# A change to a kernel

A Trainium2 kernel in raw Bass. Each change is traced through the code before it is run; then its result is given, and at the end why.

## The inputs

From the reference program:

~~~python
kernel_name = 'mk_hybrid_d1_jaxref_r4_d22c1f'
~~~

The reference program's inputs, by name, type and shape:

~~~text
L0_attn_a_x: float32 [4, 2048, 256]
L0_attn_a_W_q: float32 [256, 256]
L0_attn_a_W_k: float32 [256, 256]
L0_attn_a_W_v: float32 [256, 256]
L0_attn_a_W_o: float32 [256, 256]
L0_attn_a_b_o: float32 [256]
L0_attn_b_time_decay: float32 [256]
L0_attn_b_time_mix_k: float32 [256]
L0_attn_b_time_mix_v: float32 [256]
L0_attn_b_time_mix_r: float32 [256]
L0_attn_b_Wk: float32 [256, 256]
L0_attn_b_Wv: float32 [256, 256]
L0_attn_b_Wr: float32 [256, 256]
L0_attn_b_Wo: float32 [256, 256]
L0_ffn_W_exp: float32 [256, 1024]
L0_ffn_b_exp: float32 [1024]
L0_ffn_up_weights: float32 [10, 512, 2, 2]
L0_ffn_up_bias: float32 [1024]
L0_ffn_down_weights: float32 [10, 512, 2, 2]
L0_ffn_W_con: float32 [1024, 256]
L0_ffn_b_con: float32 [256]
L0_ffn_down_bias: float32 [256]
~~~

## The kernel

This version passes the check below. Parts that the changes do not touch are left out, as marked.

~~~python
from contextlib import ExitStack
import concourse.bass as bass
# ... lines 3 to 8 stand in the diff
P = 128
BATCH, SEQ, D = 4, 2048, 256
HEADS, HD = 16, 16
HID = 1024
STAGES = 10
CT = D // P
HT = HID // P
BLK = 512
TT = BLK // P
BPS = SEQ // BLK
NBLK = BATCH * BPS
# ... lines 20 to 31 left out
class Steps:
    LEAD = 38
    RING = 3
    PBUF = 8
    def __init__(self):
# ... lines 37 to 39 left out
        self.first = {}
# ... lines 41 to 43 left out
        for g in range(GROUPS):
            self.first[g] = len(self.tiles)
            for r in range(2 * g + 1):
                kind = "full" if r < 2 * g else "diag"
# ... lines 48 to 53 left out
                late = 2 + (kind == "diag")
# ... lines 55 to 100 left out
    def add(self, kind, step, what):
        self.plan.setdefault(kind, []).append((step, what))
    def due(self, kind, step, u, before=True, after=True):
# ... lines 104 to 109 left out
    def ring_due(self, step, u):
        s = step % self.n
        end = (self.ring_of_step + [len(self.ring)])[s + 1]
        for at in range(self.ring_of_step[s], end):
            rel, kind, number = self.ring[at]
# ... lines 115 to 117 left out
    def before(self, at, v):
        rel = self.ring[at][0]
        for back in range(self.RING, 4 * self.RING):
            lap, place = divmod(at - back, len(self.ring))
            other, kind, number = self.ring[place]
# ... lines 123 to 128 left out
    def banks_due(self, step, u, after=True):
# ... lines 130 to 134 left out
ST = Steps()
def wait(eng, sem, value):
    if isinstance(value, int) and value <= 0:
        return
    eng.wait_ge(sem, value)
# ... lines 140 to 145 left out
def consts_phase(nc, k, w):
    with ExitStack() as ctx:
        sb = lambda n, s, d=F32: ctx.enter_context(nc.sbuf_tensor(n, s, d))
        ps = lambda n, s, d=F32: ctx.enter_context(nc.psum_tensor(n, s, d))
        sem = lambda n: ctx.enter_context(nc.semaphore(n))
# ... lines 151 to 154 left out
        low = [sb(f"low{i}", [P, HID]) for i in range(2)]
        low_up = sb("low_up", [P, HID])
        low_down = sb("low_down", [P, HID])
        product = sb("product", [P, 2, HID])
        exp_rows = sb("exp_rows", [P, CT, HID])
        exp_cols = sb("exp_cols", [P, HT, D + 1])
        up_x = [sb(f"up_x{i}", [P, HT, D + 1]) for i in range(2)]
        down_x = [sb(f"down_x{i}", [P, HT, D + 1]) for i in range(2)]
        scaled = sb("scaled", [P, HT, D + 1])
        up_bias = sb("up_bias_cols", [P, HT])
# ... lines 165 to 170 stand in the diff
        square_loaded = sem("c_square_loaded")
        rows_loaded = sem("c_rows_loaded")
# ... lines 173 to 191 left out
        down_applied = sem("c_down_applied")
        down_copied = sem("c_down_copied")
# ... lines 194 to 199 stand in the diff
        def pair(stage, n):
            s = 2 ** (stage - LOW)
# ... lines 202 to 204 left out
        def _(sp):
# ... lines 206 to 221 left out
            for i, m in enumerate((w.b_o, w.b_con, w.down_bias)):
                sp.dma_start(rows[:, i], m.rearrange("(o n) -> o n", o=1)).then_inc(rows_loaded, 16)
            sp.dma_start(k.w_o[:], w.W_o.rearrange("(t p) n -> p t n", p=P)).then_inc(small_loaded, 16)
            for i, m in enumerate((w.time_decay, w.time_mix_v, w.time_mix_r)):
                sp.dma_start(k.channel[:, i, :], m.rearrange("(t p) -> p t", p=P),
                             allow_slow_non_contiguous=True).then_inc(small_loaded, 16)
# ... lines 228 to 233 stand in the diff
            pool.wait_ge(ident_step, 1)
            pool.affine_select(out=k.ident[:], in_=k.ident[:], compare_op=ALU.not_equal, fill=1.0, base=0,
# ... lines 236 to 248 left out
            pool.tensor_tensor(rows[:, 1], rows[:, 1], rows[:, 2], ALU.add).then_inc(rows_added, 1)
# ... lines 250 to 254 left out
        def _(dve):
            count = [0]
            def high_stages(which, x, stages, base):
                for m, stage in enumerate(stages):
                    src, dst = x[m % 2], x[(m + 1) % 2]
                    for n in range(PAIRS):
                        a, b = pair(stage, n)
                        for r, out in enumerate((a, b)):
# ... lines 263 to 265 left out
                            dve.scalar_tensor_tensor(
                                dst[:, out, 0:wide], src[:, b, 0:wide],
                                high_w[:, which, stage - LOW, n, rc:rc + 1], scaled[:, 2 * n + r, 0:wide],
                                ALU.mult, ALU.add).then_inc(high_done, 1)
                    dve.wait_ge(high_done, base + (m + 1) * PAIRS * 2)
            def low_stages(which, out):
# ... lines 272 to 275 left out
                for m in range(LOW):
# ... lines 277 to 290 left out
                    for c in range(2):
                        part = weights[:, :, c] if which == 0 else weights[:, c]
                        half = v[:, c].unsqueeze(1).broadcast_to(shape)
                        dve.tensor_tensor(product[:, c].rearrange("p (r b s) -> p r b s", r=2, s=s), part, half,
                                          ALU.mult).then_inc(low_step, 1)
                        count[0] += 1
                    dve.wait_ge(low_step, count[0])
                    dve.tensor_tensor(o, product[:, 0].rearrange("p (r b s) -> p r b s", r=2, s=s),
                                      product[:, 1].rearrange("p (r b s) -> p r b s", r=2, s=s),
                                      ALU.add).then_inc(low_stage, 1)
# ... lines 301 to 307 left out
            dve.tensor_tensor(k.hidden_bias[:], up_x[HIGH % 2][:, :, D], up_bias[:], ALU.add).then_inc(bias_ready, 1)
            dve.wait_ge(bias_ready, 1)
        @block.scalar
        def _(act):
# ... lines 312 to 315 left out
            for m, stage in enumerate(range(STAGES - 1, LOW - 1, -1)):
                if m:
                    act.wait_ge(high_done, m * PAIRS * 2)
                for n in range(PAIRS):
                    a, _ = pair(stage, n)
# ... lines 321 to 323 left out
            for t in range(2):
                act.wait_ge(turned, t + 1)
                act.activation(exp_cols[:, 4 * t:4 * t + 4, 0:D],
                               bank[:, 2 * t:2 * t + 2, :].rearrange("p b (t n) -> p (b t) n", n=D),
                               ACT.Copy).then_inc(exp_copied, 1)
# ... lines 329 to 333 left out
            act.activation(k.w_vo[:], bank[:, 6].rearrange("p (a n) -> p a n", a=CT), ACT.Copy).then_inc(vo_copied, 1)
            act.wait_ge(small_loaded, 5 * 16)
            act.activation(k.channel[:, 3, :], k.channel[:, 0, :], ACT.Exp).then_inc(k.setup_done, 1)
            act.wait_ge(k.setup_done, 1)
            act.activation(k.channel[:, 4, :], k.channel[:, 3, :], ACT.Exp, scale=-1.0).then_inc(k.setup_done, 1)
            for t in range(HT):
                act.wait_ge(applied, t + 1)
                act.activation(up_x[0][:, t], bank[:, t, 0:D + 1], ACT.Copy).then_inc(up_copied, 1)
            for m, stage in enumerate(range(LOW, STAGES)):
                act.wait_ge(up_copied, HT)
# ... lines 344 to 347 left out
                for n in range(PAIRS):
                    a, _ = pair(stage, n)
                    for r in range(2):
                        act.activation(scaled[:, 2 * n + r], up_x[m % 2][:, a], ACT.Copy,
# ... lines 352 to 362 stand in the diff
        @block.tensor
        def _(pe):
            pe.wait_ge(ident_step, 2)
            pe.wait_ge(exp_loaded, 2 * 16)
            for t in range(HT):
                for c in range(CT):
                    ins = pe.transpose(bank[:, t // 2, (t % 2) * D + c * P:(t % 2) * D + (c + 1) * P],
# ... lines 370 to 393 left out
            pe.wait_ge(up_copied, HT)
# ... lines 395 to 405 left out
def project_phase(nc, k, w):
    with ExitStack() as ctx:
        sb = lambda n, s, d=F32: ctx.enter_context(nc.sbuf_tensor(n, s, d))
        sem = lambda n: ctx.enter_context(nc.semaphore(n))
# ... lines 410 to 412 left out
        x_in = sb("a_x", [P, 2, TT, D])
# ... lines 414 to 421 left out
        p_turn = ctx.enter_context(nc.psum_tensor("a_turn", [P, CT, BLK], F32))
        p_qk = ctx.enter_context(nc.psum_tensor("a_qk", [P, 2 * CT, BLK], F32))
        p_v = ctx.enter_context(nc.psum_tensor("a_v", [P, TT, D], F32))
        x_loaded = [sem(f"a_x_loaded{i}") for i in range(2)]
        stat_step = sem("a_stat_step")
        stats_done = sem("a_stats_done")
        eps_added = sem("a_eps_added")
        rstd_done = sem("a_rstd_done")
        xn_done = sem("a_xn_done")
# ... lines 431 to 439 left out
        stored = [sem(f"a_stored{i}") for i in range(2)]
# ... lines 441 to 450 left out
        def is_last(b, j):
            return isinstance(b, int) and (b, j) == (BATCH - 1, BPS - 1)
        @block.sync
        def _(sp):
# ... lines 455 to 458 left out
            def store(b, j):
# ... lines 460 to 467 left out
                for m in range(2 * CT):
                    dst = k.q_parts if m < CT else k.k_parts
                    sp.dma_start(dst[b * CT + m % CT, :, :, j * BLK:(j + 1) * BLK].rearrange("i r s -> r i s"),
                                 part[:, z, :, m, :]).then_inc(stored[z], 16)
            def load(b, j):
                t = b * BPS + j
                wait(sp, xn_done, TT * (t - 1))
# ... lines 475 to 483 stand in the diff
                    else:
                        store(b - 1, BPS - 1)
            sequences(sp, body)
            store(BATCH - 1, BPS - 1)
            for z in range(2):
# ... lines 489 to 495 stand in the diff
                apart(pool)
# ... lines 497 to 504 stand in the diff
                for m in range(2 * CT):
# ... lines 506 to 513 stand in the diff
                t = b * BPS + j
                z = j % 2
                wait(dve, x_loaded[z], 16 * (b * (BPS // 2) + j // 2 + 1))
                for a in range(TT):
                    dve.bn_stats(stats[:, z, a], x_in[:, z, a]).then_inc(stat_step, 1)
                wait(dve, stat_step, TT * (t + 1))
                wait(dve, rstd_done, t - 1)
                apart(dve)
                for a in range(TT):
                    dve.bn_aggr(mean_var[:, z, a], stats[:, z, a]).then_inc(stats_done, 1)
                wait(dve, stats_done, TT * (t + 1))
                wait(dve, rstd_done, t + 1)
                wait(dve, turned, t - 1)
                for a in range(TT):
                    dve.tensor_scalar(xn[:, z, a], x_in[:, z, a], mean_var[:, z, a, 0:1], rstd[:, z, a:a + 1],
                                      ALU.subtract, ALU.mult).then_inc(xn_done, 1)
            def split(b, j):
                t = b * BPS + j
                z = j % 2
                for m in range(2 * CT):
                    wait(dve, part1, 4 * t + m + 1)
                    wait(dve, part3, 4 * (t - 2) + m + 1) if not (isinstance(t, int) and t < 2) else None
                    dve.tensor_tensor(rest[:, z, m], p_qk[:, m], part[:, z, 0, m], ALU.subtract)\
                        .then_inc(rest_done, 1)
                for m in range(2 * CT):
                    wait(dve, rest_done, 4 * t + m + 1)
                    if m == 0 and not (isinstance(t, int) and t < 2):
# ... lines 541 to 550 stand in the diff
            def turn(b, j):
# ... lines 552 to 555 left out
                for c in range(CT):
                    act.activation(xt[:, z, c], p_turn[:, c], ACT.Copy).then_inc(xt_done, 1)
            def body(b, j):
                t = b * BPS + j
                z = j % 2
                if not is_last(b, j):
                    turn(b, j + 1) if j + 1 < BPS else turn(b + 1, 0)
                for m in range(2 * CT):
                    wait(act, qk_done, 4 * t + m + 1)
                    if m == 0 and not (isinstance(t, int) and t < 2):
                        wait(act, stored[z], 16 * 2 * CT * (b * (BPS // 2) + j // 2))
                    act.activation(part[:, z, 0, m], p_qk[:, m], ACT.Copy).then_inc(part1, 1)
                wait(act, v_done, t + 1)
                for g in range(HG):
                    act.activation(
                        k.v_all[:, b * HG + g, TT * j:TT * j + TT, :] if isinstance(b, int) else
                        k.v_all[:, bass.ds(b * HG + g, 1), TT * j:TT * j + TT, :].rearrange("p u t d -> p (u t) d"),
                        p_v[:, :, g * GH * HD:(g + 1) * GH * HD], ACT.Copy).then_inc(v_copied, 1)
# ... lines 574 to 576 left out
        def _(pe):
            def turn(b, j):
                t = b * BPS + j
                z = j % 2
                wait(pe, xn_done, TT * (t + 1))
# ... lines 582 to 587 left out
            def body(b, j):
                t = b * BPS + j
                z = j % 2
                if not is_last(b, j):
                    turn(b, j + 1) if j + 1 < BPS else turn(b + 1, 0)
                wait(pe, xt_done, CT * (t + 1))
                for m in range(2 * CT):
                    wait(pe, rest_done, 4 * (t - 1) + m + 1) if not (isinstance(t, int) and t < 1) else None
                    for c in range(CT):
                        ins = pe.matmul(p_qk[:, m], w_qk[:, c, m * P:(m + 1) * P], xt[:, z, c],
                                        start=(c == 0), stop=(c == CT - 1))
                    ins.then_inc(qk_done, 1)
                wait(pe, v_copied, HG * t)
                for a in range(TT):
                    for c in range(CT):
                        ins = pe.matmul(p_v[:, a], xt[:, z, c, a * P:(a + 1) * P], w_v[:, c],
                                        start=(c == 0), stop=(c == CT - 1))
                ins.then_inc(v_done, 1)
# ... lines 606 to 608 left out
def attention_phase(nc, k):
    with ExitStack() as ctx:
        sb = lambda n, s, d=F32: ctx.enter_context(nc.sbuf_tensor(n, s, d))
        ps = lambda n, s, d=F32: ctx.enter_context(nc.psum_tensor(n, s, d))
        sem = lambda n: ctx.enter_context(nc.semaphore(n))
# ... lines 614 to 667 left out
        def _(sp):
            def load(u, z):
                wait(sp, score_ready, N * (u - 1))
                apart(sp)
                wait(sp, bank_ready, 2 * N * (u - 1))
                apart(sp)
                for i in range(len(Q_PART)):
                    for dst, src, p in ((q_op, k.q_parts, Q_PART[i]), (k_op, k.k_parts, K_PART[i])):
                        sp.dma_start(dst[z][i * HD:(i + 1) * HD, :, :],
                                     src[u // 2, p, z * GH * HD:(z + 1) * GH * HD]
                                     .rearrange("(h r) s -> r h s", r=HD)).then_inc(loaded[z], 16)
            load(0, 0)
            def step(u, z, s, before, after):
# ... lines 681 to 697 left out
        def _(pool):
# ... lines 699 to 724 left out
            def step(u, z, s, before, after):
                for v, rel in ST.due("values", s, u, False, after):
                    values(v, (z + rel) % 2)
                if 0 <= s < N and ST.tiles[s][0] != "full":
                    kind = ST.tiles[s][0]
# ... lines 730 to 753 left out
        def _(dve):
            def bank_max(v, j, bank):
                g, pieces = ST.banks[j]
                wait(dve, bank_ready, 2 * N * v + j + 1)
                if len(pieces) == 1:
                    h, qb, key, n, _ = pieces[0]
# ... lines 760 to 787 left out
            def step(u, z, s, before, after):
                for v, _, kind, number, at in ST.ring_due(s, u):
                    bank = p_r[:, at % ST.RING]
# ... lines 791 to 799 left out
        def _(act):
            def step(u, z, s, before, after):
# ... lines 802 to 817 left out
        def _(pe):
            pe.wait_ge(ones_made, 5)
            def scores_for_max(v, y, j, bank):
                g, pieces = ST.banks[j]
# ... lines 822 to 834 left out
            def scores(u, z, s):
                kind, g, h, kb = ST.tiles[s]
# ... lines 837 to 857 left out
            def values_product(v, y, g, kind, kb, half, first, rounds, masked):
# ... lines 859 to 873 left out
                if half == 0:
                    if kind == "diag":
                        wait(pe, prob_masked, ST.masked * v + masked)
                    else:
                        wait(pe, prob_ready, N * v + first + GH)
# ... lines 879 to 895 left out
            def turn_shift(v, y, g, bank):
                wait(pe, split_step, 4 * (G * v + g + 1))
                pe.transpose(bank[:, 0:P // 2].bitcast(BF16), shift_cols[:], k.ident_b[:]).then_inc(shift_turned, 1)
            def into_ring(v, rel, z, kind, number, at):
# ... lines 900 to 906 left out
                bank = p_r[:, at % ST.RING]
                {"bank": scores_for_max, "shift": turn_shift, "ctx": turn_ctx}[kind](v, (z + rel) % 2, number, bank)
            def step(u, z, s, before, after):
# ... lines 910 to 914 left out
                for v, rel, *what in ST.due("pv", s, u, before, after):
                    values_product(v, (z + rel) % 2, *what)
                for v, rel, *entry in entries[1:]:
                    into_ring(v, rel, z, *entry)
# ... lines 919 to 941 stand in the diff
        rstd = sb("rstd", [P, 2, TT])
        p_turn = ps("turn", [P, CT, BLK])
# ... lines 944 to 975 stand in the diff
        out_tiles = w.out.rearrange(tiles, n=BPS, p=P)
        LAST = (BATCH - 1, BPS - 1)
        def sequences(eng, body):
            for j in range(BPS):
                body(0, j)
            with eng.Fori(1, BATCH - 1) as b:
                for j in range(BPS):
                    body(b, j)
            for j in range(BPS):
                body(BATCH - 1, j)
        def following(b, j):
            if isinstance(b, int) and (b, j) == LAST:
                return None
            return (b, j + 1) if j + 1 < BPS else (b + 1, 0)
        def resident(t):
# ... lines 991 to 1001 stand in the diff
                wait(sp, turn_a, t - 1)
                apart(sp)
                for g in range(HG):
                    sp.dma_start(side[:, z, :, g * GH * HD:(g + 1) * GH * HD],
                                 k.ctx[b * HG + g, j * BLK:(j + 1) * BLK, :].rearrange("(a p) c -> p a c", p=P))\
                        .then_inc(x_loaded[z], 16)
            def store(b, j):
# ... lines 1009 to 1012 left out
                sp.dma_start(out_tiles[t], side[:, z]).then_inc(stored[z], 16)
            if first:
                sequences(sp, load)
            else:
                sequences(sp, store)
                for z in range(2):
                    sp.wait_ge(stored[z], 16 * NBLK // 2)
        @block.gpsimd
        def _(pool):
            def inverse_std(i, t):
                wait(pool, stats_done[i], TT * (t + 1))
                apart(pool)
                pool.tensor_scalar(var_eps[:, i], mean_var[:, i, :, 1], EPS, None, ALU.add).then_inc(eps_added[i], 1)
                wait(pool, eps_added[i], t + 1)
                pool.tensor_tensor(rstd[:, i], var_eps[:, i], k.minus_half[:], ALU.pow).then_inc(rstd_done[i], 1)
            def body(b, j):
                t = b * BPS + j
                z = j % 2
                if first:
                    wait(pool, x_loaded[z], 16 * (1 + HG) * (b * (BPS // 2) + j // 2 + 1))
                    for a in range(TT):
                        ins = pool.tensor_tensor(x_in[:, z, a], x_in[:, z, a], k.row_bias[:, 0], ALU.add)
                    ins.then_inc(biased, 1)
                else:
                    inverse_std(0, t)
                inverse_std(1, t)
                wait(pool, x_ready, t - 1)
                for a in range(TT):
                    ins = pool.tensor_tensor(x_bias[:, z, a], x_mid[:, z, a], k.row_bias[:, 1], ALU.add)
                ins.then_inc(bias_done, 1)
            sequences(pool, body)
        @block.vector
        def _(dve):
            def norm(i, x, out, t, out_free, out_value):
                for a in range(TT):
                    dve.bn_stats(stats[:, i, a], x[:, a]).then_inc(stat_step[i], 1)
                wait(dve, stat_step[i], TT * (t + 1))
                wait(dve, rstd_done[i], t)
                apart(dve)
                for a in range(TT):
                    dve.bn_aggr(mean_var[:, i, a], stats[:, i, a]).then_inc(stats_done[i], 1)
                wait(dve, stats_done[i], TT * (t + 1))
                wait(dve, rstd_done[i], t + 1)
                wait(dve, out_free, out_value)
                for a in range(TT):
# ... lines 1058 to 1084 stand in the diff
                wait(dve, w_ready, t + 1)
                wait(dve, bias_done, t - 1)
                if first:
                    wait(dve, biased, t + 1)
                    for a in range(2):
                        ins = dve.tensor_tensor(x_mid[:, z, 2 * a:2 * a + 2], p_w[:, 2 * a:2 * a + 2],
                                                x_in[:, z, 2 * a:2 * a + 2], ALU.add)
                    ins.then_inc(w_read, 1)
# ... lines 1093 to 1105 stand in the diff
                else:
                    wait(dve, mid_ready, t + 1)
                norm(1, x_mid[:, z], xn, t, turn_b, t)
# ... lines 1109 to 1115 stand in the diff
                wait(dve, y_ready, t + 1)
                wait(dve, bias_done, t + 1)
                if not first and not (isinstance(t, int) and t < 2):
                    wait(dve, stored[z], 16 * (b * (BPS // 2) + j // 2))
                out = resident(t) if first else side[:, z]
                for a in range(2):
                    ins = dve.tensor_tensor(out[:, 2 * a:2 * a + 2], p_y[:, 2 * a:2 * a + 2],
                                            x_bias[:, z, 2 * a:2 * a + 2], ALU.add)
# ... lines 1124 to 1141 stand in the diff
        def _(act):
            def copy_a(b, j):
                t = b * BPS + j
                wait(act, turn_a, t + 1)
                if first:
                    wait(act, w_ready, t)
                else:
                    wait(act, diffed, CT * t)
                for c in range(CT):
                    ins = act.activation(a_t[:, c], p_turn[:, c], ACT.Copy)
                ins.then_inc(copied_a, 1)
            def copy_b(b, j):
                t = b * BPS + j
# ... lines 1155 to 1178 stand in the diff
                gelus(b, j, 0, 2)
                if after:
                    copy_a(*after)
                gelus(b, j, 2, 6)
                if after:
                    gate_of(*after)
                gelus(b, j, 6, HT)
                if after:
                    copy_b(*after)
            sequences(act, body)
        @block.tensor
        def _(pe):
            def turns_a(b, j):
                t = b * BPS + j
                z = j % 2
                if first:
# ... lines 1195 to 1205 stand in the diff
                t = b * BPS + j
                wait(pe, xn_done[1], t + 1)
                wait(pe, copied_a, t + 1)
                for c in range(CT):
                    for a in range(TT):
                        ins = pe.transpose(p_turn[:, c, a * P:(a + 1) * P], xn[:, a, c * P:(c + 1) * P], k.ident[:])
# ... lines 1212 to 1216 left out
                                        start=(c == 0), stop=(c == CT - 1))
                return ins
# ... lines 1219 to 1225 stand in the diff
                t = b * BPS + j
                if first:
                    wait(pe, copied_a, t + 1)
                    wait(pe, w_read, t)
# ... lines 1230 to 1255 stand in the diff
            gate_product(0, 0)
            layer_product(0, 0)
            turns_b(0, 0)
            def body(b, j):
                after = following(b, j)
                up(b, j, 0, 2)
                if after:
                    turns_a(*after)
                up(b, j, 2, 6)
                if after:
                    gate_product(*after)
# ... lines 1267 to 1282 stand in the diff
        k.ident_b = sb("ident_b", [P, P], BF16)
        k.causal = sb("causal", [P, P], BF16)
        k.minus_half = sb("minus_half", [P, TT])
        k.row_bias = sb("row_bias", [P, 2, D])
        k.hidden_bias = sb("hidden_bias", [P, HT])
        k.channel = sb("channel", [P, 5, CT])
# ... lines 1289 to 1304 stand in the diff
        "L0_attn_a_W_o": "W_o", "L0_attn_a_b_o": "b_o", "L0_attn_b_time_decay": "time_decay",
        "L0_attn_b_time_mix_k": "time_mix_k", "L0_attn_b_time_mix_v": "time_mix_v",
# ... lines 1307 to 1327 left out
~~~

## The check

Each version is built for the chip and then run in the instruction-level simulator with its race detector on. The run must end, and the outputs must be finite and agree with the reference within bounds. A version can fail by a data race, a semaphore race, a deadlock, NaN or inf, wrong values, a read of memory that it has not written, or a refusal by the build. The simulator fills memory that was never written with NaN and refuses most reads of bytes that still belong to an earlier tile.

## Change 1, to the kernel above

~~~diff
--- before.py
+++ after.py
@@ -3,6 +3,7 @@
 from concourse import mybir
 F32 = mybir.dt.float32
 BF16 = mybir.dt.bfloat16
+F32R = mybir.dt.float32r
 ALU = mybir.AluOpType
 ACT = mybir.ActivationFunctionType
 AX = mybir.AxisListType
@@ -165,6 +166,8 @@
         square = sb("square_weights", [P, 3, CT, D])
         wo_t = sb("wo_turned", [P, CT, D])
         rows = sb("bias_rows", [1, 3, D])
+        up_matrix = sb("up_matrix", [P, CT, HID])
+        down_matrix = sb("down_matrix", [P, HT, D])
         bank = ps("c_bank", [P, 8, 512])
         con_loaded = sem("c_con_loaded")
         exp_loaded = sem("c_exp_loaded")
@@ -194,6 +197,7 @@
         bias_ready = sem("c_bias_ready")
         up_turned = sem("c_up_turned")
         matrix_copied = sem("c_matrix_copied")
+        matrix_stored = sem("c_matrix_stored")
         block = ctx.enter_context(nc.Block())
         PAIRS = HT // 2
         HIGH_OPS = HIGH * PAIRS * 2
@@ -228,6 +232,13 @@
             sp.dma_start(up_bias[:], w.up_bias.rearrange("(t p) -> p t", p=P),
                          allow_slow_non_contiguous=True).then_inc(small_loaded, 16)
             sp.wait_ge(small_loaded, 5 * 16)
+            for t in range(4):
+                sp.wait_ge(down_copied, t + 1)
+                sp.dma_start(k.down_dram[:, 2 * t:2 * t + 2], down_matrix[:, 2 * t:2 * t + 2]).then_inc(matrix_stored, 16)
+            for c in range(CT):
+                sp.wait_ge(matrix_copied, c + 1)
+                sp.dma_start(k.up_dram[:, c], up_matrix[:, c]).then_inc(matrix_stored, 16)
+            sp.wait_ge(matrix_stored, 16 * (4 + CT))
         @block.gpsimd
         def _(pool):
             pool.memset(k.ident[:], 0.0).then_inc(ident_step, 1)
@@ -352,11 +363,11 @@
                                        scale=high_w[:, 0, stage - LOW, n, 2 * r:2 * r + 1]).then_inc(high_scaled, 1)
             for t in range(4):
                 act.wait_ge(down_applied, t + 1)
-                act.activation(k.down_matrix[:, 2 * t:2 * t + 2], bank[:, t].rearrange("p (t n) -> p t n", n=D),
+                act.activation(down_matrix[:, 2 * t:2 * t + 2], bank[:, t].rearrange("p (t n) -> p t n", n=D),
                                ACT.Copy).then_inc(down_copied, 1)
             for c in range(CT):
                 act.wait_ge(up_turned, c + 1)
-                act.activation(k.up_matrix[:, c], bank[:, 4 + 2 * c:6 + 2 * c].rearrange("p b n -> p (b n)"),
+                act.activation(up_matrix[:, c], bank[:, 4 + 2 * c:6 + 2 * c].rearrange("p b n -> p (b n)"),
                                ACT.Copy).then_inc(matrix_copied, 1)
             act.wait_ge(matrix_copied, CT)
             act.wait_ge(down_copied, 4)
@@ -475,9 +486,10 @@
                 apart(sp)
                 sp.dma_start(x_in[:, j % 2], x_tiles[t]).then_inc(x_loaded[j % 2], 16)
             load(0, 0)
+            load(0, 1)
             def body(b, j):
-                if not is_last(b, j):
-                    load(b, j + 1) if j + 1 < BPS else load(b + 1, 0)
+                if not (isinstance(b, int) and b == BATCH - 1 and j >= BPS - 2):
+                    load(b, j + 2) if j + 2 < BPS else load(b + 1, j + 2 - BPS)
                 if not (isinstance(b, int) and (b, j) == (0, 0)):
                     if j:
                         store(b, j - 1)
@@ -489,7 +501,7 @@
                 sp.wait_ge(stored[z], 16 * 2 * CT * NBLK // 2)
         @block.gpsimd
         def _(pool):
-            def body(b, j):
+            def inverse_std(b, j):
                 t = b * BPS + j
                 z = j % 2
                 wait(pool, stats_done, TT * (t + 1))
@@ -497,8 +509,6 @@
                 pool.tensor_scalar(var_eps[:, z], mean_var[:, z, :, 1], EPS, None, ALU.add).then_inc(eps_added, 1)
                 wait(pool, eps_added, t + 1)
                 pool.tensor_tensor(rstd[:, z], var_eps[:, z], k.minus_half[:], ALU.pow).then_inc(rstd_done, 1)
-                if not (isinstance(b, int) and (b, j) == (0, 0)):
-                    split(b, j - 1) if j else split(b - 1, BPS - 1)
             def split(b, j):
                 t = b * BPS + j
                 z = j % 2
@@ -506,8 +516,13 @@
                     wait(pool, part2, 4 * t + m + 1)
                     pool.tensor_tensor(part[:, z, 2, m], rest[:, z, m], part[:, z, 1, m], ALU.subtract)\
                         .then_inc(part3, 1)
+            inverse_std(0, 0)
+            inverse_std(0, 1)
+            def body(b, j):
+                split(b, j)
+                if not (isinstance(b, int) and b == BATCH - 1 and j >= BPS - 2):
+                    inverse_std(b, j + 2) if j + 2 < BPS else inverse_std(b + 1, j + 2 - BPS)
             sequences(pool, body)
-            split(BATCH - 1, BPS - 1)
         @block.vector
         def _(dve):
             def norm(b, j):
@@ -541,10 +556,11 @@
                         wait(dve, stored[z], 16 * 2 * CT * (b * (BPS // 2) + j // 2))
                     dve.tensor_copy(part[:, z, 1, m], rest[:, z, m]).then_inc(part2, 1)
             norm(0, 0)
+            norm(0, 1)
             def body(b, j):
-                if not is_last(b, j):
-                    norm(b, j + 1) if j + 1 < BPS else norm(b + 1, 0)
                 split(b, j)
+                if not (isinstance(b, int) and b == BATCH - 1 and j >= BPS - 2):
+                    norm(b, j + 2) if j + 2 < BPS else norm(b + 1, j + 2 - BPS)
             sequences(dve, body)
         @block.scalar
         def _(act):
@@ -919,23 +935,27 @@
             units(pe, step)
 def block_pass(nc, k, w, first):
     name = "d" if first else "e"
+    norms = (1,) if first else (0, 1)
+    RAW = 4
     with ExitStack() as ctx:
         sb = lambda n, s, d=F32: ctx.enter_context(nc.sbuf_tensor(f"{name}_{n}", s, d))
         ps = lambda n, s, d=F32: ctx.enter_context(nc.psum_tensor(f"{name}_{n}", s, d))
         sem = lambda n: ctx.enter_context(nc.semaphore(f"{name}_{n}"))
-        x_in = sb("x_in", [P, 2, TT, D])
+        x_in = sb("x_in", [P, 2 if first else 1, TT, D])
         side = sb("side", [P, 2, TT, D])
         a_t = sb("a_t", [P, CT, BLK])
-        state = sb("state", [P, CT, 1 + BLK])
-        diff = sb("diff", [P, CT, BLK])
-        v_in = sb("v_in", [P, CT, BLK])
-        r_in = sb("r_in", [P, CT, BLK])
-        gate = sb("gate", [P, TT, D])
+        if not first:
+            state = sb("state", [P, CT, 1 + BLK])
+            diff = sb("diff", [P, CT, BLK])
+            gate = diff[:].rearrange("p c n -> p (c n)").rearrange("p (a n) -> p a n", a=TT)
+            v_in = sb("v_in", [P, CT, BLK])
+            r_in = sb("r_in", [P, CT, BLK])
         x_mid = sb("x_mid", [P, 2, TT, D])
         x_bias = sb("x_bias", [P, 2, TT, D])
         xn = sb("xn", [P, TT, D])
-        x_t = sb("x_t", [P, CT, BLK])
-        hidden = sb("hidden", [P, HT, BLK])
+        x_t = [sb(f"x_t{i}", [P, CT, BLK], F32R) for i in range(2)]
+        hidden = [sb(f"hidden{i}", [P, HT, BLK], F32R) for i in range(2)]
+        gelu = sb("gelu", [P, RAW, BLK])
         stats = sb("stats", [P, 2, TT, 6])
         mean_var = sb("mean_var", [P, 2, TT, 2])
         var_eps = sb("var_eps", [P, 2, TT])
@@ -944,32 +964,40 @@
         p_h = ps("h", [P, 2, BLK])
         p_y = ps("y", [P, TT, D])
         p_w = ps("w", [P, TT, D])
-        x_loaded = [sem(f"x_loaded{i}") for i in range(2)]
-        biased = sem("biased")
         turn_a = sem("turn_a")
         copied_a = sem("copied_a")
         turn_b = sem("turn_b")
         copied_b = sem("copied_b")
         h_ready = sem("h_ready")
-        h_done = sem("h_done")
-        r_ready = sem("r_ready")
-        gate_done = sem("gate_done")
+        low_b = sem("low_b")
+        gelu_done = sem("gelu_done")
+        h_high = sem("h_high")
+        h_low = sem("h_low")
         w_ready = sem("w_ready")
         w_read = sem("w_read")
-        mid_ready = sem("mid_ready")
         bias_done = sem("bias_done")
         y_ready = sem("y_ready")
         x_ready = sem("x_ready")
-        stat_step = [sem(f"stat_step{i}") for i in range(2)]
-        stats_done = [sem(f"stats_done{i}") for i in range(2)]
-        eps_added = [sem(f"eps_added{i}") for i in range(2)]
-        rstd_done = [sem(f"rstd_done{i}") for i in range(2)]
-        xn_done = [sem(f"xn_done{i}") for i in range(2)]
-        carried = sem("carried")
-        summed = sem("summed")
-        diffed = sem("diffed")
-        mixed = sem("mixed")
-        stored = [sem(f"stored{i}") for i in range(2)]
+        stat_step = {i: sem(f"stat_step{i}") for i in norms}
+        stats_done = {i: sem(f"stats_done{i}") for i in norms}
+        eps_added = {i: sem(f"eps_added{i}") for i in norms}
+        rstd_done = {i: sem(f"rstd_done{i}") for i in norms}
+        xn_done = {i: sem(f"xn_done{i}") for i in norms}
+        if first:
+            biased = sem("biased")
+            weights_loaded = [sem(f"weights_loaded{i}") for i in range(4)]
+            weights_high = sem("weights_high")
+            weights_low = sem("weights_low")
+            x_loaded = [sem(f"x_loaded{i}") for i in range(2)]
+        else:
+            r_ready = sem("r_ready")
+            gate_done = sem("gate_done")
+            mid_ready = sem("mid_ready")
+            carried = sem("carried")
+            summed = sem("summed")
+            diffed = sem("diffed")
+            mixed = sem("mixed")
+            stored = [sem(f"stored{i}") for i in range(2)]
         block = ctx.enter_context(nc.Block())
         tiles = "b (n j p) c -> (b n) p j c"
         x_tiles = w.x.rearrange(tiles, n=BPS, p=P)
@@ -991,11 +1019,24 @@
             if isinstance(t, int):
                 return k.x_all[:, t]
             return k.x_all[:, bass.ds(t, 1)].rearrange("p u a n -> p (u a) n")
+        pieces = []
+        for i in range(4):
+            h = i % 2
+            raw = k.x_all[:, NBLK // 2 + i].rearrange("p a n -> p (a n)")
+            if i < 2:
+                pieces.append((k.up_dram[:, h], raw, *[x[:, h] for x in k.up_half]))
+            else:
+                four = slice(h * HT // 2, (h + 1) * HT // 2)
+                pieces.append((k.down_dram[:, four], raw.rearrange("p (t n) -> p t n", n=D),
+                               *[x[:, four] for x in k.down_half]))
         @block.sync
         def _(sp):
             def load(b, j):
                 t = b * BPS + j
                 z = j % 2
+                if (t if isinstance(t, int) else 0) == 1:
+                    for i, (dram, raw, _, _) in enumerate(pieces):
+                        sp.dma_start(raw, dram).then_inc(weights_loaded[i], 16)
                 wait(sp, w_read, t - 1)
                 apart(sp)
                 sp.dma_start(x_in[:, z], x_tiles[t]).then_inc(x_loaded[z], 16)
@@ -1058,27 +1099,46 @@
                     ins = dve.tensor_scalar(out[:, a], x[:, a], mean_var[:, i, a, 0:1], rstd[:, i, a:a + 1],
                                             ALU.subtract, ALU.mult)
                 ins.then_inc(xn_done[i], 1)
-            def decay_sum(b, j):
-                t = b * BPS + j
-                wait(dve, copied_a, t + 1)
-                if j == 0:
-                    dve.memset(state[:, :, 0:1], 0.0).then_inc(carried, 1)
+            def decay_sum(b, j, step):
+                t = b * BPS + j
+                if step == 0:
+                    wait(dve, copied_a, t + 1)
+                    if j == 0:
+                        dve.memset(state[:, :, 0:1], 0.0).then_inc(carried, 1)
+                    else:
+                        dve.tensor_copy(state[:, :, 0:1], state[:, :, BLK:BLK + 1]).then_inc(carried, 1)
+                    wait(dve, carried, t + 1)
+                    for c in range(CT):
+                        dve.tensor_tensor_scan(state[:, c, 1:BLK + 1],
+                                               k.channel[:, 4, c:c + 1].broadcast_to([P, BLK]), a_t[:, c],
+                                               state[:, c, 0:1], ALU.mult, ALU.add).then_inc(summed, 1)
+                elif step == 1:
+                    wait(dve, summed, CT * (t + 1))
+                    for c in range(CT):
+                        dve.tensor_tensor(diff[:, c], a_t[:, c], state[:, c, 0:BLK], ALU.subtract)\
+                            .then_inc(diffed, 1)
                 else:
-                    dve.tensor_copy(state[:, :, 0:1], state[:, :, BLK:BLK + 1]).then_inc(carried, 1)
-                wait(dve, carried, t + 1)
-                for c in range(CT):
-                    dve.tensor_tensor_scan(state[:, c, 1:BLK + 1], k.channel[:, 4, c:c + 1].broadcast_to([P, BLK]),
-                                           a_t[:, c], state[:, c, 0:1], ALU.mult, ALU.add).then_inc(summed, 1)
-                wait(dve, summed, CT * (t + 1))
-                for c in range(CT):
-                    dve.tensor_tensor(diff[:, c], a_t[:, c], state[:, c, 0:BLK], ALU.subtract).then_inc(diffed, 1)
-                wait(dve, diffed, CT * (t + 1))
-                wait(dve, w_ready, t)
-                for c in range(CT):
-                    for m, out in ((2, r_in), (1, v_in)):
+                    m, out = ((2, r_in), (1, v_in))[step - 2]
+                    wait(dve, diffed, CT * (t + 1))
+                    wait(dve, w_ready, t)
+                    for c in range(CT):
                         ins = dve.scalar_tensor_tensor(out[:, c], diff[:, c], k.channel[:, m, c:c + 1],
                                                        state[:, c, 0:BLK], ALU.mult, ALU.add)
-                ins.then_inc(mixed, 1)
+                    ins.then_inc(mixed, 1)
+            def low_half_of_matrices():
+                for i, (_, raw, high, low) in enumerate(pieces):
+                    wait(dve, weights_high, i + 1)
+                    dve.tensor_tensor(low, raw, high, ALU.subtract).then_inc(weights_low, 1)
+            def low_half_of_turned(b, j):
+                t = b * BPS + j
+                for c in range(CT):
+                    wait(dve, copied_b, CT * t + c + 1)
+                    dve.tensor_tensor(x_t[1][:, c], p_turn[:, c], x_t[0][:, c], ALU.subtract).then_inc(low_b, 1)
+            def low_half_of_hidden(b, j, m):
+                t = b * BPS + j
+                wait(dve, h_high, HT * t + m + 1)
+                dve.tensor_tensor(hidden[1][:, m], gelu[:, m % RAW], hidden[0][:, m], ALU.subtract)\
+                    .then_inc(h_low, 1)
             def front(b, j):
                 t = b * BPS + j
                 z = j % 2
@@ -1093,13 +1153,11 @@
                 else:
                     wait(dve, gate_done, t + 1)
                     for a in range(2):
-                        ins = dve.tensor_tensor(diff[:].rearrange("p c n -> p (c n)")[:, a * BLK:(a + 1) * BLK],
-                                                p_w[:, 2 * a:2 * a + 2].rearrange("p a n -> p (a n)"),
-                                                gate[:, 2 * a:2 * a + 2].rearrange("p a n -> p (a n)"), ALU.mult)
+                        ins = dve.tensor_tensor(gate[:, 2 * a:2 * a + 2], p_w[:, 2 * a:2 * a + 2],
+                                                gate[:, 2 * a:2 * a + 2], ALU.mult)
                     ins.then_inc(w_read, 1)
                     wait(dve, w_read, t + 1)
-                    ins = dve.tensor_tensor(x_mid[:, z], diff[:].rearrange("p c n -> p (c n)")
-                                            .rearrange("p (a n) -> p a n", a=TT), resident(t), ALU.add)
+                    ins = dve.tensor_tensor(x_mid[:, z], gate, resident(t), ALU.add)
                 ins.then_inc(mid_ready, 1) if not first else None
                 if first:
                     wait(dve, w_read, t + 1)
@@ -1109,7 +1167,7 @@
             def norm_front(b, j):
                 if not first:
                     t = b * BPS + j
-                    norm(0, resident(t), x_in[:, j % 2], t, turn_a, t - 1)
+                    norm(0, resident(t), x_in[:, 0], t, turn_a, t)
             def back(b, j):
                 t = b * BPS + j
                 z = j % 2
@@ -1124,18 +1182,24 @@
                 ins.then_inc(x_ready, 1)
             norm_front(0, 0)
             if not first:
-                decay_sum(0, 0)
+                for step in range(4):
+                    decay_sum(0, 0, step)
             front(0, 0)
-            if not first:
-                norm_front(0, 1)
+            if first:
+                low_half_of_matrices()
+            norm_front(0, 1)
+            low_half_of_turned(0, 0)
             def body(b, j):
                 after = following(b, j)
+                for m in range(HT):
+                    low_half_of_hidden(b, j, m)
+                    if after and not first and 1 <= m < 5:
+                        decay_sum(*after, m - 1)
                 if after:
-                    if not first:
-                        decay_sum(*after)
                     front(*after)
-                    if not first and following(*after):
+                    if following(*after):
                         norm_front(*following(*after))
+                    low_half_of_turned(*after)
                 back(b, j)
             sequences(dve, body)
         @block.scalar
@@ -1155,24 +1219,35 @@
                 wait(act, turn_b, t + 1)
                 wait(act, h_ready, HT * t)
                 for c in range(CT):
-                    ins = act.activation(x_t[:, c], p_turn[:, c], ACT.Copy)
-                ins.then_inc(copied_b, 1)
+                    act.activation(x_t[0][:, c], p_turn[:, c], ACT.Copy).then_inc(copied_b, 1)
             def gate_of(b, j):
                 if not first:
                     t = b * BPS + j
                     wait(act, r_ready, t + 1)
+                    wait(act, mixed, 2 * t + 2)
                     wait(act, w_read, t)
                     for a in range(2):
                         ins = act.activation(gate[:, 2 * a:2 * a + 2], p_w[:, 2 * a:2 * a + 2], ACT.Sigmoid)
                     ins.then_inc(gate_done, 1)
             def gelus(b, j, lo, hi):
                 t = b * BPS + j
-                for m in range(lo, hi):
-                    wait(act, h_ready, HT * t + m + 1)
-                    act.activation(hidden[:, m], p_h[:, m % 2], ACT.Gelu, bias=k.hidden_bias[:, m:m + 1])\
-                        .then_inc(h_done, 1)
+                for m in range(lo, hi + (hi == HT)):
+                    if m < HT:
+                        wait(act, h_ready, HT * t + m + 1)
+                        wait(act, h_low, HT * t + m + 1 - RAW)
+                        act.activation(gelu[:, m % RAW], p_h[:, m % 2], ACT.Gelu,
+                                       bias=k.hidden_bias[:, m:m + 1]).then_inc(gelu_done, 1)
+                    if m > 0:
+                        wait(act, gelu_done, HT * t + m)
+                        act.activation(hidden[0][:, m - 1], gelu[:, (m - 1) % RAW], ACT.Copy).then_inc(h_high, 1)
+            def high_half_of_matrices():
+                for i, (_, raw, high, _) in enumerate(pieces):
+                    wait(act, weights_loaded[i], 16)
+                    act.activation(high, raw, ACT.Copy).then_inc(weights_high, 1)
             copy_a(0, 0)
             gate_of(0, 0)
+            if first:
+                high_half_of_matrices()
             copy_b(0, 0)
             def body(b, j):
                 after = following(b, j)
@@ -1195,11 +1270,11 @@
                     wait(pe, x_loaded[z], 16 * (1 + HG) * (b * (BPS // 2) + j // 2 + 1))
                 else:
                     wait(pe, xn_done[0], t + 1)
-                wait(pe, copied_b, t)
+                wait(pe, low_b, CT * t)
                 source = side if first else x_in
                 for c in range(CT):
                     for a in range(TT):
-                        ins = pe.transpose(p_turn[:, c, a * P:(a + 1) * P], source[:, z, a, c * P:(c + 1) * P],
+                        ins = pe.transpose(p_turn[:, c, a * P:(a + 1) * P], source[:, z if first else 0, a, c * P:(c + 1) * P],
                                            k.ident[:])
                 ins.then_inc(turn_a, 1)
             def turns_b(b, j):
@@ -1219,7 +1294,7 @@
             def gate_product(b, j):
                 if not first:
                     t = b * BPS + j
-                    wait(pe, mixed, t + 1)
+                    wait(pe, mixed, 2 * t + 1)
                     wait(pe, w_read, t)
                     rows_product(p_w, r_in, k.w_r).then_inc(r_ready, 1)
             def layer_product(b, j):
@@ -1230,26 +1305,32 @@
                     rows_product(p_w, a_t, k.w_o).then_inc(w_ready, 1)
                 else:
                     wait(pe, gate_done, t + 1)
+                    wait(pe, mixed, 2 * t + 2)
                     rows_product(p_w, v_in, k.w_vo).then_inc(w_ready, 1)
+            HALVES = ((0, 0), (0, 1), (1, 0))
             def up(b, j, lo, hi):
                 t = b * BPS + j
                 if lo == 0:
-                    wait(pe, copied_b, t + 1)
+                    wait(pe, low_b, CT * (t + 1))
+                    if first and not (isinstance(t, int) and t > 0):
+                        wait(pe, weights_low, 4)
                 for m in range(lo, hi):
-                    wait(pe, h_done, HT * t + m - 1)
+                    wait(pe, gelu_done, HT * t + m - 1)
                     for c in range(CT):
-                        ins = pe.matmul(p_h[:, m % 2], k.up_matrix[:, c, m * P:(m + 1) * P], x_t[:, c],
-                                        start=(c == 0), stop=(c == CT - 1))
+                        for l, r in HALVES:
+                            ins = pe.matmul(p_h[:, m % 2], k.up_half[l][:, c, m * P:(m + 1) * P], x_t[r][:, c],
+                                            start=(c == 0 and l + r == 0), stop=(c == CT - 1 and l == 1))
                     ins.then_inc(h_ready, 1)
             def down(b, j, lo, hi):
                 t = b * BPS + j
                 if lo == 0:
-                    wait(pe, h_done, HT * (t + 1))
+                    wait(pe, h_low, HT * (t + 1))
                     wait(pe, x_ready, t)
                 for a in range(lo, hi):
                     for m in range(HT):
-                        ins = pe.matmul(p_y[:, a], hidden[:, m, a * P:(a + 1) * P], k.down_matrix[:, m],
-                                        start=(m == 0), stop=(m == HT - 1))
+                        for l, r in HALVES:
+                            ins = pe.matmul(p_y[:, a], hidden[l][:, m, a * P:(a + 1) * P], k.down_half[r][:, m],
+                                            start=(m == 0 and l + r == 0), stop=(m == HT - 1 and l == 1))
                 if hi == TT:
                     ins.then_inc(y_ready, 1)
             turns_a(0, 0)
@@ -1267,16 +1348,18 @@
                 up(b, j, 6, HT)
                 if after:
                     layer_product(*after)
-                down(b, j, 0, 2)
+                down(b, j, 0, TT - 1)
                 if after:
                     turns_b(*after)
-                down(b, j, 2, TT)
+                down(b, j, TT - 1, TT)
             sequences(pe, body)
 def hybrid_block(nc, w):
     k = Shared()
     k.q_parts = nc.dram_tensor("q_parts", (UNITS // 2, 3, P, SEQ), BF16, kind="Internal").ap()
     k.k_parts = nc.dram_tensor("k_parts", (UNITS // 2, 3, P, SEQ), BF16, kind="Internal").ap()
     k.ctx = nc.dram_tensor("ctx", (UNITS, SEQ, GH * HD), F32, kind="Internal").ap()
+    k.up_dram = nc.dram_tensor("up_matrix_dram", (P, CT, HID), F32, kind="Internal").ap()
+    k.down_dram = nc.dram_tensor("down_matrix_dram", (P, HT, D), F32, kind="Internal").ap()
     with ExitStack() as ctx:
         sb = lambda n, s, d=F32: ctx.enter_context(nc.sbuf_tensor(n, s, d))
         k.ident = sb("ident", [P, P])
@@ -1289,16 +1372,16 @@
         k.w_o = sb("w_o", [P, CT, D])
         k.w_r = sb("w_r", [P, CT, D])
         k.w_vo = sb("w_vo", [P, CT, D])
-        k.up_matrix = sb("up_matrix", [P, CT, HID])
-        k.down_matrix = sb("down_matrix", [P, HT, D])
         k.setup_done = ctx.enter_context(nc.semaphore("setup_done"))
         consts_phase(nc, k, w)
         with nc.sbuf_tensor("v_all", [P, UNITS, KB, GH * HD], F32) as v_all:
             k.v_all = v_all
             project_phase(nc, k, w)
             attention_phase(nc, k)
-        with nc.sbuf_tensor("x_all", [P, NBLK, TT, D], F32) as x_all:
-            k.x_all = x_all
+        with ExitStack() as late:
+            k.x_all = late.enter_context(nc.sbuf_tensor("x_all", [P, NBLK, TT, D], F32))
+            k.up_half = [late.enter_context(nc.sbuf_tensor(f"up_half{i}", [P, CT, HID], F32R)) for i in range(2)]
+            k.down_half = [late.enter_context(nc.sbuf_tensor(f"down_half{i}", [P, HT, D], F32R)) for i in range(2)]
             block_pass(nc, k, w, True)
             block_pass(nc, k, w, False)
 _INS = {"L0_attn_a_x": "x", "L0_attn_a_W_q": "W_q", "L0_attn_a_W_k": "W_k", "L0_attn_a_W_v": "W_v",
~~~

### Trace

**Step 1. Hunks in order.**
- `F32R` dtype is added.
- consts_phase: local `up_matrix` and `down_matrix`, semaphore `matrix_stored`; SP stores both to `k.up_dram` and `k.down_dram`; the ACT copies are retargeted.
- project_phase: load, norm and inverse_std run two blocks ahead; pool `split` is un-delayed.
- block_pass buffers: `x_in` has one slot in the second pass, `gate` aliases `diff`, `x_t`, `hidden` (pairs, F32R) and `gelu` (4 slots) are new; semaphores become conditional.
- `pieces` stages weights through `x_all[8..11]`.
- DVE: decay_sum comes in four steps, low halves are added, and order changes. ACT: gelu and high copy. PE: three products each, `low_b`, `mixed` counts, and down split 3+1.
- hybrid_block: DRAM tensors, `up_half`, `down_half`.

**Step 2. Space, second pass, bytes per partition.** Shared: 512+256+256+16+2048+32+40+3·2048 = 9304. `x_all` is 16·4·256·4 = 65536. The halves take 4·8192 = 32768. Pass buffers: x_in 4096, side 8192, a_t 4096, state 4104, diff, v_in and r_in 12288, x_mid and x_bias 16384, xn 4096, x_t 8192, hidden 32768, gelu 8192, small 320, making 102728. The total is 210336. The Trainium skill's SBUF page puts the usable part near 208 KiB, so about 2,500 bytes remain. The first pass needs less: x_in grows by 4096 but state, diff, v_in and r_in (16392) go. In consts, 16384 moves from shared to local, so its sum is unchanged.

**Step 3. Weights through DRAM.** SP waits `down_copied, t + 1` and `matrix_copied, c + 1` before each DMA, then `matrix_stored, 16 * (4 + CT)` = 96 for all six. The write has landed before the later phase reads. In block_pass the loads are issued once, at t=1, each with its own semaphore waited at 16. ACT waits that, DVE waits `weights_high, i + 1`, and PE waits `weights_low, 4`. Could DVE's `back` overwrite the staging? Slot 8 is written at t=8 on DVE, behind `wait(dve, y_ready, t + 1)`, which PE raises after its `wait(pe, weights_low, 4)`, so DVE's own reads are covered, and ACT's reads precede weights_high. Closed. Shapes: [P,1024] against [P,1024], [P,4,256] against [P,4,256].

**Step 4. Project phase.** `load(t+2)` waits `xn_done, TT * (t+1)`, meaning norm(t) is finished with x_in[z]. DVE norm(t+2) needs rstd t+3 from pool inverse_std(t+2), which follows pool split(t), fed by DVE split(t) just before it. It also waits `turned` at t+1, so PE has turned block t; PE turn(t) belongs to body(t-1). SP's store(t-2) precedes load(t+2) and needs only split(t-2). ACT at t needs stored(t-2), issued in SP body(t-1) behind load(t+1), which needs norm(t-1), done in DVE body(t-3). No cycle. Last trips: guard `j >= BPS - 2` stops at t=15. The x_loaded counts per parity are unchanged, one DMA per slot in flight. The store body is left out and unchanged.

**Step 5. PSUM p_turn.** DVE now reads it too, so who frees it? turns_a waits `low_b, CT * t`, all DVE reads of the previous block. DVE reads bank c after `copied_b, CT * t + c + 1`, while ACT may be in bank c+1: different banks. turns_b follows copied_a. `x_t[0]` is rewritten by copy_b after `h_ready, HT * t`, which means up(t-1) finished; x_t[1] follows copied_b and inherits that order.

**Step 6. Gelu ring.** For block t, m=0 waits h_low 8t−3, so item 8t−4, the former owner of slot 0, has been read. m=4 waits 8t+1: item 0. Copy m−1 waits gelu_done 8t+m. Calls (0,2), (2,6), (6,8) run m = 0..1, 2..5, 6..8, so copy 7 happens at m=8. `hidden` reuse: the h_ready of up(t+1) comes behind down(t) on PE, and matmuls complete in program order according to the TensorE page. PE up m waits gelu_done 8t+m−1, freeing bank m%2.

**Step 7. Deadlock in the second pass?** After ACT gelus(0,2), h_high is 8t+1. copy_a(t+1) needs turns_a(t+1), which needs xn_done[0] from norm_front(t+1), run in DVE body(t−1). DVE low(1) waits for ACT m=2, after copy_a; step 0 then has its input. Step 2 follows low(3) (ACT m=4), step 3 follows low(4) (ACT m=5). gate_of then needs mixed 2(t+1)+2, which step 3 supplies without low(5). r_ready needs only mixed 2(t+1)+1 and up through m=5. No cycle. layer_product waits gate_done and mixed 2(t+1)+2. down waits h_low 8(t+1), issued before front(t+1).

**Step 8. norm_front with one x_in slot.** For block t+2 it waits turn_a t+2, meaning turns_a(t+1) read slot 0; PE issues that inside body(t). Pool reaches inverse_std(0,t+2) after x_ready ≥ t, given by back(t−1). Prologue: norm_front(1) waits turn_a 1, from turns_a(0). Both hold.

**Step 9. Gate aliasing diff.** Sigmoid overwrites diff after `mixed, 2 * t + 2`, the last read of diff. The previous block's `tensor_tensor(x_mid[:, z], gate, resident(t)...)` happens after w_read; is ACT's w_read wait too early? The mixed increment for t comes from DVE after that add, and DVE waited mid_ready. Closed. v_in and r_in rewrites wait `w_ready, t`.

**Step 10. Accumulation and operands.** start is set only for first (c or m) with l+r=0; stop on the last with l=1. The hi·hi, hi·lo and lo·hi products leave a tiny lo·lo term. p_y[:,3] starts after column 2 is complete in bank 1, so clearing bits harms nothing. Both matmul operands are F32R, written by ACT or DVE; outputs are F32 within a bank. Each DVE op has at most one PSUM input. How coarsely F32R rounds, the Trainium skill does not say; the split bounds it.

**Step 11. Conditional names.** `x_loaded`, `biased` are used only under first; `stored`, `mid_ready`, `gate_done`, `mixed` only otherwise. Index 0 of the dictionaries is used only in the second pass. `norm_front(0, 1)` does nothing in the first.

**Step 12. Weighing.** No fault is found. The riskiest new access is sigmoid into diff's bytes, closed by `wait(act, mixed, 2 * t + 2)`; the tight space sum and F32R rules are the residual risk. The forecast is that the version passes.

Verdict before the run: it passes the check (chance of passing: 80 in 100).

### Result

The version passed the check.

## Why change 1 passed

A near version failed with a data race:

~~~text
RaceCondition: Single-core race (core 0)
WRITE(e_diff) without proper synchronization with prior op READ(e_diff) which is DVE instruction #3555, but this WRITE is only synchronized with DVE instructions through #3554.
Prior Instruction I-18629 : DVE TensorScalarPtr wait:S[e_diffed]>=2 out=[dt.float32@e_v_in_set:[[1024, 128], [1, 512]]] in=[dt.float32@e_diff_set:[[1024, 128], [1, 512]], dt.float32@channel_set+2:[[10, 128], [1, 1]], dt.float32@e_state_set:[[1026, 128], [1, 512]]] op0=AluOpType.mult reverse0=False op1=AluOpType.add reverse1=False apply_transpose=False is_tensor_scalar_addr=False is_scalar_tensor_tensor=True is_tensor_tensor_scan=False negate_second_output=False 
[cut]
~~~

From that version to this one:

~~~diff
--- before.py
+++ after.py
@@ -1225,4 +1225,5 @@
                     t = b * BPS + j
                     wait(act, r_ready, t + 1)
+                    wait(act, mixed, 2 * t + 2)
                     wait(act, w_read, t)
                     for a in range(2):
~~~

In the second pass `gate` is now a view of `diff`, so ACT's Sigmoid writes the bytes that DVE's mixing step reads. That step is split: `decay_sum` with step 2 makes `r_in` and raises `mixed` to 2t+1, and step 3 makes `v_in` and raises it to 2t+2. PE's `gate_product` waits only for 2t+1, so `r_ready` carries nothing about the `v_in` reads. The line that keeps it right is `wait(act, mixed, 2 * t + 2)` in `gate_of`, which differs between the two versions.

Without it, the message names READ(e_diff) by DVE #3555, with output `e_v_in`, wait `e_diffed` >= 2 and scalar `channel_set+2`: block 0, step 3, c=0. The write is synchronized only through #3554, which fits the last `r_in` operation, the one that increments `mixed`. The writing instruction is cut off; it is likely the first Sigmoid.

The rule comes from code and message: every reader of shared bytes must be covered by a wait before another engine overwrites them. Before the change `gate` had its own buffer, so the Sigmoid could not touch `diff`. The same wait also orders the previous block's read of `gate` in `x_mid`, because DVE waited `mid_ready` before that `mixed` increment.

The trace in hindsight. The forecast was right. Step 9 decided it: it found the `gate` and `diff` aliasing and named the wait on 2t+2 as the closing line. Step 7 had correctly noted that `r_ready` needs only 2(t+1)+1. The space sum of 210336 bytes, with about 2,500 left of about 208 KiB, recounts correctly. Step 4 leans on the partly left-out `store` body. The pass settles, for build and simulator, the open doubts about space and F32R operands; F32R accuracy on the chip was not run.

To carry over. When a buffer becomes an alias of another and the step that reads it is split into separately counted parts, check that the overwriting engine waits for the last reading part, not for a result that depends only on the first.
